# A change to a kernel

A Trainium2 kernel in raw Bass. Each change is traced through the code before it is run; then its result is given, and at the end why.

## The inputs

The reference program's inputs, by name, type and shape:

~~~text
x: float32 [3125, 128]
src: int32 [100000]
dst: int32 [100000]
edge_type_4: int32 [100000]
edge_weight: float32 [100000]
L0_gnn_W1w: float32 [128, 128]
L0_gnn_W1b: float32 [128]
L0_gnn_U1w: float32 [128, 128]
L0_gnn_U1b: float32 [128]
L0_gnn_W2w: float32 [128, 128]
L0_gnn_W2b: float32 [128]
L0_gnn_U2w: float32 [128, 128]
L0_gnn_U2b: float32 [128]
L0_gnn_W3w: float32 [128, 128]
L0_gnn_W3b: float32 [128]
L0_gnn_U3w: float32 [128, 128]
L0_gnn_U3b: float32 [128]
L0_gnn_bn_g: float32 [128]
L0_gnn_bn_b: float32 [128]
L0_gnn_m_w0: float32 [128, 128]
L0_gnn_m_b0: float32 [128]
L0_gnn_m_bng: float32 [128]
L0_gnn_m_bnb: float32 [128]
L0_gnn_m_w1: float32 [128, 128]
L0_gnn_m_b1: float32 [128]
L1_gnn_W: float32 [4, 128, 128]
L1_gnn_attn_src: float32 [4, 4, 32]
L1_gnn_attn_dst: float32 [4, 4, 32]
L1_gnn_bias: float32 [128]
L1_gnn_ln_gamma: float32 [128]
L1_gnn_ln_beta: float32 [128]
L2_gnn_q_w: float32 [128, 128]
L2_gnn_q_b: float32 [128]
L2_gnn_k_w: float32 [128, 128]
L2_gnn_v_w: float32 [128, 128]
L2_gnn_out_w: float32 [128, 128]
L2_gnn_out_b: float32 [128]
L2_gnn_g1: float32 [128]
L2_gnn_b1: float32 [128]
L2_gnn_lin1_w: float32 [512, 128]
L2_gnn_lin1_b: float32 [512]
L2_gnn_lin2_w: float32 [128, 512]
L2_gnn_lin2_b: float32 [128]
L2_gnn_g2: float32 [128]
L2_gnn_b2: float32 [128]
L3_gnn_Wm: float32 [257, 128]
L3_gnn_bm: float32 [128]
L3_gnn_W1: float32 [256, 128]
L3_gnn_b1: float32 [128]
L3_gnn_W2: float32 [128, 128]
L3_gnn_b2: float32 [128]
~~~

## The kernel

This version passes the check below. Parts that the changes do not touch are left out, as marked.

~~~python
from contextlib import ExitStack, contextmanager
import concourse.bass as bass
from concourse import mybir
F32 = mybir.dt.float32
F16 = mybir.dt.float16
BF16 = mybir.dt.bfloat16
I32 = mybir.dt.int32
ALU = mybir.AluOpType
ACT = mybir.ActivationFunctionType
AX = mybir.AxisListType
P = 128
N, D, E = 3125, 128, 100000
NB = -(-N // P)
NP = NB * P
TAIL = N - (NB - 1) * P
HALF = 14
BODY = 2 * HALF
TURNS = 28
T = BODY * TURNS
EP = P * T
LAST = E - (P - 1) * T
assert EP >= E and 0 < LAST <= T
# ... lines 23 to 25 left out
assert T == LOOPS * RING * HALF
# ... lines 27 to 31 left out
POOLED = BODY - PLACED
PAIRS = PLACED // 2
HOTS = 4
TABS = 4
SLOT = 132
HALF_N = N // 2
# ... lines 38 to 43 stand in the diff
H2, D2 = 8, 16
FF = 4
R1 = REL * D + 2 * RH
R2 = D + 2 * H2
HS = D + H1
# ... lines 49 to 65 left out
def spread(ap, axis, shape):
    return ap.unsqueeze(axis).broadcast_to(shape)
def hold(eng, sem, value):
    eng.wait_ge(sem, value)
    eng.nop(nofuse=True)
# ... lines 71 to 73 left out
    def sem(name):
        sems.append(nc.alloc_semaphore(f"{of}_{name}"))
        return sems[-1]
# ... lines 77 to 79 left out
def lanes(rows):
    return rows[0:EP, :].rearrange("(p t) f -> p t f", p=P)
def allocate(nc, ctx):
# ... lines 83 to 85 left out
    def dram(name, shape, dt=F32):
        return nc.dram_tensor(name, shape, dt, kind="Internal").ap()
    m.src = sb("src", [P, T + AHEAD], I32)
    m.src_rel = sb("src_rel", [P, T + AHEAD], I32)
    m.val = sb("val", [P, T])
    m.keep = sb("keep", [P, T + BODY])
    m.reset = sb("reset", [P, T + BODY])
# ... lines 93 to 102 left out
    m.ident = sb("ident", [P, P])
# ... lines 104 to 111 left out
    m.rows = sb("rows", [P, len(ROWS), D])
    m.w_rel = sb("w_rel", [P, REL, D])
    m.w3 = sb("w3", [P, 5, D])
    m.edge_w = sb("edge_w", [P, D])
    m.lane_end = sb("lane_end", [P, R1])
    m.order_w = sb("order_w", [P, 1])
    m.order_top = sb("order_top", [P, 1])
# ... lines 119 to 125 stand in the diff
    m.rows1 = dram("rows1", [EP + 1 + P, R1])
    m.rows2 = dram("rows2", [EP + 1 + P, R2])
    m.rows3 = dram("rows3", [EP + 1 + P, D])
    m.table1 = dram("table1", [NP * REL, HS])
    m.dst1 = dram("dst1", [NP, RH])
    m.query2 = dram("query2", [NP, D])
    m.table2 = dram("table2", [NP, 2 * D])
    m.table3 = dram("table3", [NP, D])
    return m
class Arena:
    def __init__(self, m):
        self.m, self.at = m, 0
    def __call__(self, *shape, dt=F32):
# ... lines 139 to 141 left out
        words = n if dt not in (BF16, F16) else -(-n // 2)
# ... lines 143 to 152 left out
def setup_phase(nc, m, I):
    with phase(nc, "setup_phase") as sem:
        A = Arena(m)
# ... lines 156 to 166 left out
        iota = A(P, dt=BF16)
# ... lines 168 to 174 left out
        deg, tot, incl, end1, tmp, ones_nb = (A(NB) for _ in range(6))
        count, firstf, whole = A(1), A(1), A(1)
        zeros = A(BODY * D)
# ... lines 178 to 184 stand in the diff
        const = sem("constants_made")
        l_dst, l_edge, l_x, l_prev = sem("dst_loaded"), sem("edges_loaded"), sem("x_loaded"), sem("prev_loaded")
# ... lines 187 to 190 left out
        hot_made = [sem(f"hot_made{h}") for h in range(2)]
# ... lines 192 to 195 left out
        l_src, srcf_made = sem("src_loaded"), sem("src_as_float")
        src_done, src_kept, src_stored = sem("src_turned"), sem("src_kept"), sem("src_stored")
        ids_made = sem("node_ids_made")
        ps = m.psum
        WGROUPS = SLOTS // 4
        (S_DSTF, S_LOI, S_HII, S_LO, S_HI, S_PREV) = range(1, 7)
        with nc.Block() as block:
            @block.gpsimd
            def _(eng):
                eng.memset(zeros, 0.0).then_inc(const, 1)
                eng.iota(iota_i, [[1, P]], base=0, channel_multiplier=0).then_inc(const, 1)
                eng.memset(nul, 0.0).then_inc(const, 1)
                eng.memset(m.ones[:, :], 1.0).then_inc(const, 1)
                eng.wait_ge(const, 4)
                eng.affine_select(out=m.ident[:, :], in_=m.ones[:, :], compare_op=ALU.is_equal, fill=0.0, base=0,
                                  pattern=[[-1, P]], channel_multiplier=1).then_inc(const, 1)
                eng.affine_select(out=m.lower[:, :], in_=m.ones[:, :], compare_op=ALU.is_gt, fill=0.0, base=0,
                                  pattern=[[-1, P]], channel_multiplier=1).then_inc(const, 1)
                eng.affine_select(out=m.tri[:, :], in_=m.ones[:, :], compare_op=ALU.is_ge, fill=0.0, base=0,
                                  pattern=[[1, P]], channel_multiplier=-1).then_inc(const, 1)
                eng.iota(spare_start, [[P, NB]], base=EP, channel_multiplier=1,
                         allow_small_or_imprecise_dtypes=True).then_inc(const, 1)
                eng.iota(m.spare[:, :], [[1, 1]], base=NP, channel_multiplier=1,
                         allow_small_or_imprecise_dtypes=True).then_inc(const, 1)
                eng.iota(spare_row, [[1, 1]], base=EP + 1, channel_multiplier=1,
                         allow_small_or_imprecise_dtypes=True).then_inc(const, 1)
                eng.iota(lane_base, [[1, 1]], base=-1, channel_multiplier=T,
                         allow_small_or_imprecise_dtypes=True).then_inc(const, 1)
# ... lines 224 to 232 stand in the diff
                eng.wait_ge(l_x, 32)
                eng.wait_ge(zeroed, 16 * ZEROS)
                eng.wait_ge(prep, S_START)
                for b in range(NB):
                    eng.indirect_dma_start(out=m.seg_rows[:, :],
                                           out_offset=bass.IndirectOffsetOnAxis(ap=m.start[:, b:b + 1], axis=0),
                                           in_=m.xN[:, b, :], in_offset=None).then_inc(scattered, 16)
                eng.wait_ge(scattered, 16 * NB)
            @block.sync
            def _(eng):
                eng.wait_ge(fixed, 6)
                for tile, name, s in ((dst, "dst", l_dst), (m.src[:, 0:T], "src", l_src),
                                      (typ, "edge_type_4", l_edge), (m.val[:, :], "edge_weight", l_edge)):
                    eng.dma_start(tile[0:112, :], I[name][0:112 * T].rearrange("(p t) -> p t", t=T)).then_inc(s, 16)
                    eng.dma_start(tile[112:127, :], I[name][112 * T:127 * T].rearrange("(p t) -> p t", t=T)).then_inc(s, 16)
                    eng.dma_start(tile[127:128, 0:LAST], I[name][127 * T:E].rearrange("(p t) -> p t", p=1)).then_inc(s, 16)
                eng.dma_start(prev_last[1:P, :], I["dst"][0:(P - 1) * T].rearrange("(p t) -> p t", t=T)[:, T - 1:T],
# ... lines 250 to 256 stand in the diff
                for rows, width in ((m.rows1, R1), (m.rows2, R2), (m.rows3, D)):
                    eng.dma_start(rows[EP + 1:EP + 1 + P, :], zeros[:, 0:width]).then_inc(zeroed, 16)
                eng.wait_ge(src_kept, 2)
                eng.dma_start(m.src_lanes[0:T, :].rearrange("(b p) l -> p b l", p=SRCB), turned_src[0:SRCB]).then_inc(src_stored, 16)
                eng.wait_ge(src_stored, 16)
            @block.scalar
            def _(eng):
# ... lines 264 to 267 left out
                eng.wait_ge(const, 1)
                eng.wait_ge(l_dst, 48)
                with eng.Fori(0, TURNS) as i:
                    eng.dma_start(lanes(m.seg_rows)[:, bass.ds(i * BODY, BODY), :].rearrange("p t f -> p (t f)"), zeros).then_inc(zeroed, 16)
# ... lines 272 to 274 left out
                for r, name in enumerate(ROWS):
                    eng.dma_start(m.rows[:, r, :], I[name].partition_broadcast(P)).then_inc(l_small, 16)
                eng.dma_start(m.w_rel[:, :, :], I["L1_gnn_W"].rearrange("r i o -> i r o")).then_inc(l_small, 16)
                for k, (name, at) in enumerate((("L3_gnn_Wm", 0), ("L3_gnn_Wm", D), ("L3_gnn_W1", 0), ("L3_gnn_W1", D), ("L3_gnn_W2", 0))):
                    eng.dma_start(m.w3[:, k, :], I[name][at:at + D, :]).then_inc(l_small, 16)
                eng.dma_start(m.edge_w[:, :], I["L3_gnn_Wm"][2 * D, :].partition_broadcast(P)).then_inc(l_small, 16)
# ... lines 281 to 286 stand in the diff
                                   ACT.Copy).then_inc(src_kept, 1)
                for g in range(WGROUPS):
                    eng.wait_ge(wt_done, g + 1)
                    eng.activation(m.wt[:, 4 * g:4 * g + 4, :], ps[:, g, :].rearrange("p (a b) -> p a b", b=P), ACT.Copy).then_inc(wt_kept, 1)
                for k, (c, w) in enumerate(CHUNKS):
                    eng.wait_ge(xt_done, k + 1)
                    eng.activation(m.xT[:, c:c + w], ps[:, k % 2, 0:w], ACT.Copy).then_inc(xt_kept, 1)
                eng.wait_ge(l_small, 16 * SMALL)
                eng.wait_ge(zeroed, 16 * ZEROS)
                for j in range(TABS):
                    eng.dma_start(m.tabs[j][0:NP, :].rearrange("(p r) f -> p (r f)", p=P), zeros[:, 0:NB * D]).then_inc(tabs_zeroed, 16)
# ... lines 298 to 304 stand in the diff
                with eng.Fori(0, TURNS) as i:
                    for h in range(2):
                        eng.wait_ge(hot_made[h], 2 * i + 2)
# ... lines 308 to 312 left out
                eng.wait_ge(prep, S_DEG)
                eng.matmul(ps[:, 6, 0:NB], m.tri[:, :], deg, start=True, stop=True)
# ... lines 315 to 323 stand in the diff
                for g in range(WGROUPS):
                    for k in range(4):
                        t = eng.transpose(ps[:, g, k * P:k * P + P], w_nat[:, 4 * g + k, :], m.ident[:, :])
                    t.then_inc(wt_done, 1)
                eng.wait_ge(l_x, 32)
                for k, (c, w) in enumerate(CHUNKS):
# ... lines 330 to 332 left out
                    for b in range(w // P):
                        t = eng.transpose(ps[:, k % 2, b * P:b * P + P], m.xN[:, c // P + b, :], m.ident[:, :])
                    t.then_inc(xt_done, 1)
            @block.vector
            def _(eng):
                eng.memset(dst[96:P, LAST:T], NP - 1).then_inc(fixed, 1)
                eng.memset(m.src[:, LAST:T + AHEAD], 0).then_inc(fixed, 1)
                eng.memset(typ[96:P, LAST:T], 0).then_inc(fixed, 1)
                eng.memset(m.val[96:P, LAST:T], 0.0).then_inc(fixed, 1)
# ... lines 342 to 346 left out
                eng.tensor_scalar(hi_i, dst, 7, None, ALU.logical_shift_right).then_inc(prep, 1)
                eng.wait_ge(prep, S_LOI)
# ... lines 349 to 355 stand in the diff
                eng.wait_ge(prep, S_PREV)
                with eng.Fori(0, TURNS) as i:
                    for h in range(2):
                        eng.wait_ge(hot_free[h], i + 1)
                        eng.tensor_tensor(hot_lo[h], spread(iota, 1, [P, HALF, P]),
                                          spread(lo[:, bass.ds(i * BODY + h * HALF, HALF)], 2, [P, HALF, P]), ALU.is_equal).then_inc(hot_made[h], 1)
                        eng.tensor_tensor(hot_hi[h], spread(iota[:, 0:NB], 1, [P, HALF, NB]),
                                          spread(hi[:, bass.ds(i * BODY + h * HALF, HALF)], 2, [P, HALF, NB]), ALU.is_equal).then_inc(hot_made[h], 1)
# ... lines 364 to 371 left out
                assert step(eng.tensor_copy(deg, ps[:, 7, 0:NB])) == S_DEG
# ... lines 373 to 410 left out
SRCB = 112
# ... lines 412 to 414 left out
ZEROS = TURNS + 6
# ... lines 416 to 423 left out
def layer0_edges(nc, m, I):
    with phase(nc, "layer0_edges") as sem:
        A = Arena(m)
        xr = [A(HALF, D) for _ in range(2)]
# ... lines 428 to 434 stand in the diff
        hot = [A(N + 1, dt=BF16)[:, 0:N] for _ in range(HOTS)]
        marks = A(3, BODY)
        old_marks = A(3, BODY)
        vals = A(BODY)
        keeps = A(BODY)
# ... lines 440 to 442 left out
        assert A.at <= ARENA - HALF_N - 1
        ps = m.psum
        sums = ps[:, 7, 0:GROUP * SLOT].rearrange("p (k c) -> p k c", c=SLOT)
        first = sem("lane_first_row")
        landed = [sem(f"x_rows_landed{h}") for h in range(2)]
        keys_in = [sem(f"keys_landed{h}") for h in range(2)]
        carried = sem("x_carried")
        staged = sem("marks_staged")
        vals_staged = sem("weights_staged")
        weighed = sem("x_weighed")
        high_made, rest_made = sem("high_parts"), sem("rests")
        mid_made, low_made = sem("middle_parts"), sem("low_parts")
        eq_made = sem("eq_made")
        hot_made = sem("one_hots_made")
        put = sem("columns_placed")
# ... lines 458 to 465 left out
        def rows_free(i, g):
            return i * POOLED + pooled(g) + len(grouped(g)) + TABS
        with nc.Block() as block:
            @block.sync
            def _(eng):
                def load(h, t):
                    eng.dma_start(xr[h], lanes(m.seg_rows)[:, t, :]).then_inc(landed[h], 16)
                def load_keys(h, t):
                    eng.dma_start(keys[h], m.src_lanes[t, :].rearrange("t l -> (t l)").partition_broadcast(P)).then_inc(keys_in[h], 16)
# ... lines 475 to 497 left out
            def _(eng):
                eng.indirect_dma_start(out=xr[1][:, HALF - 1, :], out_offset=None, in_=I["x"],
                                       in_offset=bass.IndirectOffsetOnAxis(ap=m.lane_first[:, 0:1], axis=0)).then_inc(first, 16)
# ... lines 501 to 517 left out
            def _(eng):
# ... lines 519 to 539 left out
                def rest(i, q):
                    eng.wait_ge(high_made, i * PAIRS + q + 1)
                    x = xp[q % PAIRS]
                    eng.tensor_tensor(x, x, high[q % PAIRS], ALU.subtract).then_inc(rest_made, 1)
                def lowest(i, q):
                    eng.wait_ge(mid_made, i * PAIRS + q + 1)
                    eng.tensor_tensor(low[q % PAIRS], xp[q % PAIRS], mid[q % PAIRS], ALU.subtract).then_inc(low_made, 1)
                def one_hot(i, n):
                    of, s = (old_marks, placed(n + GROUPS)) if n < 0 else (marks, placed(n))
                    eng.wait_ge(put, i * PLACED + n + 1 + PLACED - HOTS)
                    eng.tensor_scalar(hot[n % HOTS], m.node_ids, of[:, CENTRED, s:s + 1], None, ALU.is_equal).then_inc(hot_made, 1)
                def group(i, g, started):
                    h = g // PER_HALF
                    if g % PER_HALF == 0:
                        eng.wait_ge(landed[h], 16 * i + 16)
                    for s in grouped(g) + [placed(g)]:
                        j = s % HALF
                        prev = xr[h][:, j - 1, :] if j else xr[1 - h][:, HALF - 1, :]
                        eng.wait_ge(carried, i * BODY + s + 1)
                        eng.scalar_tensor_tensor(out=xr[h][:, j, :], in0=prev, scalar=keeps[:, s:s + 1], in1=xr[h][:, j, :],
                                                 op0=ALU.mult, op1=ALU.add).then_inc(carried, 1)
                    eng.wait_ge(keys_in[h], 16 * i + 16)
# ... lines 562 to 568 stand in the diff
                    if started or q >= 0:
                        if g % 2:
                            lowest(i, q)
                        else:
                            rest(i, q)
                    if started or g >= HOT_LAG:
                        one_hot(i, g - HOT_LAG)
                def turn(i, started):
                    eng.wait_ge(carried, i * BODY + 1)
                    if started:
                        hold(eng, ranked, (i * GROUPS - NAME_LAG) * 2 + 1)
                        hold(eng, hot_made, i * PLACED - HOT_LAG)
                        eng.tensor_copy(old_marks, marks).then_inc(staged, 1)
                    else:
                        eng.engine_nop().then_inc(staged, 1)
                    eng.wait_ge(staged, 5 * i + 1)
                    eng.tensor_copy(keeps, m.keep[:, bass.ds(i * BODY, BODY)]).then_inc(staged, 1)
                    eng.tensor_copy(marks[:, SRC, :], m.src[:, bass.ds(i * BODY, BODY)]).then_inc(staged, 1)
# ... lines 587 to 595 left out
                last = TURNS - 1
# ... lines 597 to 674 left out
TAB_TILES = 4
class Steps:
    def __init__(self, eng, sem, start=0):
        self.eng, self.sem, self.n = eng, sem, start
    def put(self, ins):
        ins.then_inc(self.sem, 1)
        self.n += 1
    def wait(self):
        self.eng.wait_ge(self.sem, self.n)
    def then(self, ins):
        self.put(ins)
        self.wait()
# ... lines 687 to 690 left out
        for late, stage in reversed(list(enumerate(stages))):
            if stage and 0 <= step - late < len(CHUNKS):
                stage(step - late)
def layer0_nodes(nc, m, I):
    with phase(nc, "layer0_nodes") as sem:
        A = Arena(m)
# ... lines 697 to 701 left out
        bias = A(3)
# ... lines 703 to 712 left out
        tab = [A(REL, HS) for _ in range(TAB_TILES)]
        ps = m.psum
# ... lines 715 to 743 left out
        stored = [sem(f"table_stored{k}") for k in range(TAB_TILES)]
        ed_stored, scattered = sem("dst_scores_stored"), sem("dst_scores_scattered")
        NCH = len(CHUNKS)
        with nc.Block() as block:
# ... lines 748 to 764 left out
            def _(eng):
                for b in range(NB):
                    eng.wait_ge(ed_made, b + 1)
                    eng.indirect_dma_start(out=m.seg_dst, out_offset=bass.IndirectOffsetOnAxis(ap=m.start[:, b:b + 1], axis=0),
                                           in_=ed[:, b, :], in_offset=None).then_inc(scattered, 16)
                eng.wait_ge(scattered, 16 * NB)
# ... lines 771 to 836 left out
            def _(eng):
# ... lines 838 to 869 left out
                def turned(k):
# ... lines 871 to 953 left out
class LoopSteps(Steps):
    def __init__(self, eng, sem, before):
        Steps.__init__(self, eng, sem)
        self.before = before
    def wait(self):
        self.eng.wait_ge(self.sem, self.before + self.n)
FLOOR = -1e28
COLS = HALF + 1
# ... lines 962 to 971 left out
    return eng.scalar_tensor_tensor(out=gap, in0=top, scalar=FLOOR, in1=e, op0=ALU.max, op1=ALU.subtract)
# ... lines 973 to 978 left out
def layer1_edges(nc, m, I):
    with phase(nc, "layer1_edges") as sem:
        A = Arena(m)
        states = A(2 * HALF * R1)
        rows = [states[:, h * HALF * R1:(h + 1) * HALF * R1].rearrange("p (t f) -> p t f", f=R1) for h in range(2)]
# ... lines 984 to 986 left out
        feat = [A(HALF, HS) for _ in range(RING - 1)]
        W = HALF * HS
# ... lines 989 to 999 left out
        resets = [A(RH * COLS + 1) for _ in range(2)]
        hot = [A(HALF, REL) for _ in range(2)]
        idx = [A(HALF, dt=I32) for _ in range(RING)]
# ... lines 1003 to 1006 left out
        scored, weighed, summed = sem("score_steps"), sem("weight_steps"), sem("sum_steps")
        exped, hot_made, masked, filled = sem("exponentials"), sem("relations_staged"), sem("features_apart"), sem("state_columns_filled")
        marks, kept = sem("resets_staged"), sem("keeps_staged")
        staged = [sem(f"indices_staged{k}") for k in range(RING)]
        landed = [sem(f"features_landed{k}") for k in range(RING)]
        stored, rows_free = sem("states_stored"), sem("states_free")
        def nth(i, k):
            return i * RING + k
        def half(i, k):
            return (i + k // RING, k % RING)
# ... lines 1017 to 1028 left out
            def _(eng):
                for c in range(2):
                    eng.dma_start(ed_all[:, c * T // 2:(c + 1) * T // 2, :], lanes(m.seg_dst)[:, c * T // 2:(c + 1) * T // 2, :]).then_inc(ed_in[c], 16)
                with eng.Fori(0, LOOPS) as i:
                    for k in range(RING):
                        hold(eng, summed, sums_before(i, k) + SUMS1)
                        hold(eng, filled, 2 * nth(i, k) + 4)
                        eng.dma_start(lanes(m.rows1)[:, edges(i, k), :], rows[k % 2]).then_inc(stored, 16)
                        hold(eng, stored, 16 * RING * i + 16 * k + 16)
                        eng.nop().then_inc(rows_free, 1)
            @block.gpsimd
            def _(eng):
                eng.indirect_dma_start(out=ed_first, out_offset=None, in_=m.dst1,
                                       in_offset=bass.IndirectOffsetOnAxis(ap=m.lane_first[:, 0:1], axis=0)).then_inc(ed_first_in, 16)
                with eng.Fori(0, LOOPS) as i:
                    for k in range(RING):
                        hold(eng, staged[k], i + 1)
                        hold(eng, masked, masked_before(i, k) - (RING - 1) * MASKED1)
                        hold(eng, weighed, weighed_before(i, k) - (RING - 1) * WEIGHED1)
                        for j in range(HALF):
                            eng.indirect_dma_start(out=feat[k][:, j, :], out_offset=None, in_=m.table1,
                                                   in_offset=bass.IndirectOffsetOnAxis(ap=idx[k][:, j:j + 1], axis=0)).then_inc(landed[k], 16)
# ... lines 1051 to 1196 left out
def carry_sums(nc, m, states, chunks, heads):
    with phase(nc, f"carry_sums_{heads}") as sem:
        A = Arena(m)
        W, C, H, DH = chunks * P, chunks, heads, P // heads
        R = W + 2 * C * H
# ... lines 1202 to 1204 left out
        add = [A(2, P) for _ in range(C)]
        row = A(R)
        new_max = A(C * H)
        dm = A(2, C * H)
        part = A(W + C * H)
        ps = m.psum
        row_in, fixed = sem("first_rows_landed"), sem("first_rows_fixed")
        vec = sem("vector_steps")
        wide_made, turned = sem("states_spread"), sem("states_turned")
# ... lines 1214 to 1221 left out
            def _(eng):
                eng.indirect_dma_start(out=row, out_offset=None, in_=states,
                                       in_offset=bass.IndirectOffsetOnAxis(ap=m.first_end[:, 0:1], axis=0)).then_inc(row_in, 16)
                eng.wait_ge(merged, 1)
                eng.indirect_dma_start(out=states, out_offset=bass.IndirectOffsetOnAxis(ap=m.first_fix[:, 0:1], axis=0),
                                       in_=row, in_offset=None).then_inc(fixed, 16)
                eng.wait_ge(fixed, 16)
            @block.tensor
            def _(eng):
                for c in range(C):
                    eng.wait_ge(wide_made, c + 1)
                    for k in range(3):
                        t = eng.transpose(ps[:, c, k * P:(k + 1) * P], wide[c][:, k, :], m.ident[:, :])
                    t.then_inc(turned, 1)
                for c in range(C):
                    eng.wait_ge(run_made, c + 1)
                    for k in range(3):
                        t = eng.transpose(ps[:, 4 + c, k * P:(k + 1) * P], run[c][:, k, 0:P], m.ident[:, :])
                    t.then_inc(back, 1)
            @block.scalar
            def _(eng):
                for c in range(C):
                    eng.wait_ge(exps_of, c + 1)
                    eng.activation(ex[c], ex[c], ACT.Exp).then_inc(exped, 1)
                eng.wait_ge(merge_of, 1)
                eng.activation(dm, dm, ACT.Exp).then_inc(merge_exp, 1)
# ... lines 1248 to 1303 left out
        A = Arena(m)
# ... lines 1305 to 1314 left out
        ps = m.psum
# ... lines 1316 to 1330 left out
        stored = [sem(f"keys_values_stored{k}") for k in range(2)]
# ... lines 1332 to 1334 left out
            def _(eng):
                for k in range(NCH):
                    for b in range(*blocks(k)):
                        eng.indirect_dma_start(out=st[:, b, :], out_offset=None, in_=m.rows1,
                                               in_offset=bass.IndirectOffsetOnAxis(ap=m.end[:, b:b + 1], axis=0)).then_inc(state_in[k], 16)
                for b in range(NB):
                    eng.wait_ge(q_made, b // 4 + 1)
                    eng.indirect_dma_start(out=m.seg_rows, out_offset=bass.IndirectOffsetOnAxis(ap=m.start[:, b:b + 1], axis=0),
                                           in_=q2[:, b, :], in_offset=None).then_inc(scattered, 16)
                eng.wait_ge(scattered, 16 * NB)
            @block.sync
            def _(eng):
                for k in range(NCH):
                    b0, b1 = blocks(k)
                    eng.wait_ge(kv_made, 2 * k + 2)
                    eng.dma_start(m.table2.rearrange("(b p) f -> p b f", p=P)[:, b0:b1, :], kv[k % 2][:, 0:b1 - b0, :]).then_inc(stored[k % 2], 16)
                eng.wait_ge(q_made, NCH)
                eng.dma_start(m.query2.rearrange("(b p) f -> p b f", p=P), q2[:, :, :]).then_inc(q_stored, 16)
                eng.wait_ge(q_stored, 16)
                for k in range(2):
                    eng.wait_ge(stored[k], 16 * len(range(k, NCH, 2)))
# ... lines 1356 to 1465 left out
def layer2_edges(nc, m, I):
    with phase(nc, "layer2_edges") as sem:
        A = Arena(m)
        kv = [A(HALF, 2 * D) for _ in range(RING)]
        q = [A(HALF, D) for _ in range(RING)]
        rows = [A(HALF, R2) for _ in range(2)]
# ... lines 1472 to 1479 left out
        resets = [A(H2 * COLS + 1) for _ in range(2)]
        idx = [A(HALF, dt=I32) for _ in range(RING)]
# ... lines 1482 to 1487 left out
        marks, kept = sem("resets_staged"), sem("keeps_staged")
        staged = [sem(f"indices_staged{k}") for k in range(RING)]
        landed = [sem(f"keys_values_landed{k}") for k in range(RING)]
        free = [sem(f"keys_values_used{k}") for k in range(RING)]
        stored, rows_free = sem("states_stored"), sem("states_free")
# ... lines 1493 to 1500 left out
        with nc.Block() as block:
# ... lines 1502 to 1520 left out
            def _(eng):
                eng.indirect_dma_start(out=q[RING - 1][:, HALF - 1, :], out_offset=None, in_=m.query2,
                                       in_offset=bass.IndirectOffsetOnAxis(ap=m.lane_first[:, 0:1], axis=0)).then_inc(q_first, 16)
                with eng.Fori(0, LOOPS) as i:
                    for k in range(RING):
                        hold(eng, staged[k], i + 1)
                        hold(eng, free[k], i + 1)
                        for j in range(HALF):
                            eng.indirect_dma_start(out=kv[k][:, j, :], out_offset=None, in_=m.table2,
                                                   in_offset=bass.IndirectOffsetOnAxis(ap=idx[k][:, j:j + 1], axis=0)).then_inc(landed[k], 16)
# ... lines 1531 to 1556 left out
            def _(eng):
# ... lines 1558 to 1571 left out
                def half(i, k):
                    return (i + k // RING, k % RING)
# ... lines 1574 to 1591 left out
                def add_up(i, k, scores=True, carries=True):
                    v = LoopSteps(eng, summed, sums_before(i, k))
                    h = k % 2
                    row, before = rows[h], rows[1 - h][:, HALF - 1, :]
# ... lines 1596 to 1627 left out
def layer2_nodes(nc, m, I):
    with phase(nc, "layer2_nodes") as sem:
        A = Arena(m)
# ... lines 1631 to 1647 left out
        ps = m.psum
# ... lines 1649 to 1668 left out
        stored = [sem(f"table_stored{k}") for k in range(2)]
        with nc.Block() as block:
            @block.gpsimd
            def _(eng):
                for k in range(NCH):
                    for b in range(*blocks(k)):
                        eng.indirect_dma_start(out=st[:, b, :], out_offset=None, in_=m.rows2,
                                               in_offset=bass.IndirectOffsetOnAxis(ap=m.end[:, b:b + 1], axis=0)).then_inc(state_in[k], 16)
            @block.sync
            def _(eng):
                for k in range(NCH):
                    b0, b1 = blocks(k)
                    eng.dma_start(q[:, b0:b1, :], m.query2.rearrange("(b p) f -> p b f", p=P)[:, b0:b1, :]).then_inc(own_in[k], 16)
                    eng.dma_start(kvn[:, b0:b1, :], m.table2.rearrange("(b p) f -> p b f", p=P)[:, b0:b1, :]).then_inc(own_in[k], 16)
                for k, (at, n) in enumerate(CHUNKS):
                    eng.wait_ge(t_made, k + 1)
                    eng.dma_start(m.table3.rearrange("(b p) f -> p b f", p=P)[:, at // P:(at + n) // P, :], out2(out, k, n)).then_inc(stored[k % 2], 16)
                for k in range(2):
                    eng.wait_ge(stored[k], 16 * len(range(k, NCH, 2)))
# ... lines 1688 to 1747 left out
            def _(eng):
# ... lines 1749 to 1777 left out
                def turned(k):
# ... lines 1779 to 1789 left out
            def _(eng):
# ... lines 1791 to 1856 left out
                def outputs(k):
# ... lines 1858 to 1863 left out
                    v.wait()
                    for b in range(b0, b1):
                        v.put(eng.bn_aggr(mv_n[:, b, :], st_n[:, b, :]))
                    v.wait()
                    eng.engine_nop().then_inc(varn, 1)
                def norm_behind(k):
# ... lines 1870 to 1872 left out
                    for b in range(b0, b1):
                        v.put(eng.tensor_scalar(m.xN[:, b, :], y[:, b, :], mv_n[:, b, 0:1], sd_n[:, b:b + 1], ALU.subtract, ALU.mult))
                    v.wait()
                    eng.engine_nop().then_inc(x_made, 1)
# ... lines 1877 to 1954 stand in the diff
        A = Arena(m)
        lane_max = A(P + 1)
        row = A(D)
# ... lines 1958 to 1964 left out
        ps = m.psum
        def r(name):
            return m.rows[:, ROWS.index(name), :]
# ... lines 1968 to 1975 left out
        with nc.Block() as block:
            @block.gpsimd
            def _(eng):
                eng.indirect_dma_start(out=row, out_offset=None, in_=m.rows3,
                                       in_offset=bass.IndirectOffsetOnAxis(ap=m.first_end[:, 0:1], axis=0)).then_inc(row_in, 16)
                eng.wait_ge(merged, 1)
                eng.indirect_dma_start(out=m.rows3, out_offset=bass.IndirectOffsetOnAxis(ap=m.first_fix[:, 0:1], axis=0),
                                       in_=row, in_offset=None).then_inc(fixed, 16)
                eng.wait_ge(fixed, 16)
                for k in range(NCH):
                    for b in range(*blocks(k)):
                        eng.indirect_dma_start(out=agg[:, b, :], out_offset=None, in_=m.rows3,
                                               in_offset=bass.IndirectOffsetOnAxis(ap=m.end[:, b:b + 1], axis=0)).then_inc(agg_in[k], 16)
            @block.sync
            def _(eng):
                for k in range(NCH):
                    b0, b1 = blocks(k)
                    eng.wait_ge(x_made, k + 1)
                    if b1 < NB:
                        eng.dma_start(result[b0 * P:b1 * P, :].rearrange("(b p) f -> p b f", p=P), m.xN[:, b0:b1, :]).then_inc(out_done, 16)
                    else:
                        eng.dma_start(result[b0 * P:N, :], m.xN[0:TAIL, b0, :]).then_inc(out_done, 16)
                eng.wait_ge(out_done, 16 * NCH)
# ... lines 1999 to 2032 left out
            def _(eng):
                b1 = COLUMNS.index("L3_gnn_b1")
                def turned(k):
# ... lines 2036 to 2042 left out
                def root(k):
                    first, last = blocks(k)
# ... lines 2045 to 2119 left out
    arrays, I, outs = {}, {}, []
# ... lines 2121 to 2123 left out
        I[name] = nc.dram_tensor(f"in_{name}_dram", a.shape, _mybir.dt.from_np(a.dtype), kind="ExternalInput").ap()
# ... lines 2125 to 2131 left out
~~~

## The check

Each version is built for the chip and then run in the instruction-level simulator with its race detector on. The run must end, and the outputs must be finite and agree with the reference within bounds. A version can fail by a data race, a semaphore race, a deadlock, NaN or inf, wrong values, a read of memory that it has not written, or a refusal by the build. The simulator fills memory that was never written with NaN and refuses most reads of bytes that still belong to an earlier tile.

## Change 1, to the kernel above

~~~diff
--- before.py
+++ after.py
@@ -38,6 +38,8 @@
 DEEP = 4
 NAME_LAG, HOT_LAG, PLACE_LAG = 2, 3, 4
 SRC, CENTRED, TO_SPARE = range(3)
+FOUND = 5
+BATCH = FOUND * P
 assert PLACED % HOTS == 0 and GROUPS % DEEP == 0 and POOLED % TABS == 0 and sum(SIZES) + PER_HALF == HALF and N == 2 * HALF_N + 1
 REL, H1, D1 = 4, 4, 32
 RH = REL * H1
@@ -119,7 +121,7 @@
     m.arena = sb("arena", [P, ARENA])
     m.psum = ctx.enter_context(nc.psum_tensor("psum", [P, 8, 512], F32))
     m.node_ids = m.arena[:, ARENA - HALF_N - 1:ARENA].bitcast(F16)[:, 0:N]
-    m.src_lanes = dram("src_lanes", [T, P])
+    m.src_lanes = dram("src_lanes", [T, P], F16)
     m.seg_rows = dram("seg_rows", [EP + NP, D])
     m.seg_dst = dram("seg_dst", [EP + NP, RH])
     m.tabs = [dram(f"tab{j}", [NP + P, D]) for j in range(TABS)]
@@ -178,7 +180,9 @@
         neutral = A(R1 + D)
         w_nat = A(SLOTS, P)
         srcf = A(T)
-        turned_src = A(T // SRCB, P)
+        src_c = A(T)
+        centre = A(1)
+        turned_src = A(T // SRCB, P, dt=F16)
         order_i = A(2, dt=I32)
         ids = A(N)
         fixed = sem("fixed_parts_set")
@@ -224,9 +228,10 @@
                 eng.memset(m.eps[:, :], EPS).then_inc(const, 1)
                 eng.memset(ones_nb, 1.0).then_inc(const, 1)
                 eng.memset(neutral[:, 0:R1], 0.0).then_inc(const, 1)
+                eng.memset(centre, float(-HALF_N)).then_inc(const, 1)
                 eng.iota(order_i[:, 0:1], [[1, 1]], base=127 + 63, channel_multiplier=-1).then_inc(const, 1)
                 eng.iota(order_i[:, 1:2], [[1, 1]], base=127 - 63, channel_multiplier=1).then_inc(const, 1)
-                eng.wait_ge(const, 16)
+                eng.wait_ge(const, 17)
                 eng.memset(neutral[:, R1 - RH:R1 + D], -BIG).then_inc(const, 1)
                 eng.iota(ids, [[1, N]], base=-HALF_N, channel_multiplier=0,
                          allow_small_or_imprecise_dtypes=True).then_inc(ids_made, 1)
@@ -250,7 +255,7 @@
                               allow_slow_non_contiguous=True).then_inc(l_prev, 16)
                 eng.dma_start(m.xN[:, 0:NB - 1, :], I["x"][0:(NB - 1) * P, :].rearrange("(b p) f -> p b f", p=P)).then_inc(l_x, 16)
                 eng.dma_start(m.xN[0:TAIL, NB - 1, :], I["x"][(NB - 1) * P:N, :]).then_inc(l_x, 16)
-                eng.wait_ge(const, 17)
+                eng.wait_ge(const, 18)
                 eng.dma_start(m.rows1[EP:EP + 1, :], neutral[0:1, 0:R1]).then_inc(zeroed, 16)
                 eng.dma_start(m.rows2[EP:EP + 1, :], neutral[0:1, R1 - RH - D - H2:R1 - RH + H2]).then_inc(zeroed, 16)
                 eng.dma_start(m.rows3[EP:EP + 1, :], neutral[0:1, R1:R1 + D]).then_inc(zeroed, 16)
@@ -281,6 +286,8 @@
                 eng.wait_ge(l_src, 48)
                 eng.wait_ge(fixed, 6)
                 eng.activation(srcf, m.src[:, 0:T], ACT.Copy).then_inc(srcf_made, 1)
+                eng.wait_ge(const, 18)
+                eng.activation(src_c, m.src[:, 0:T], ACT.Identity, bias=centre).then_inc(srcf_made, 1)
                 eng.wait_ge(src_done, 1)
                 for k, n in enumerate((4, T // SRCB - 4)):
                     eng.activation(turned_src[0:SRCB, 4 * k:4 * k + n, :], ps[0:SRCB, 3 + k, 0:n * P].rearrange("p (a b) -> p a b", b=P),
@@ -298,7 +305,7 @@
                 eng.wait_ge(tabs_zeroed, 16 * TABS)
             @block.tensor
             def _(eng):
-                eng.wait_ge(const, 17)
+                eng.wait_ge(const, 18)
                 eng.matmul(ps[:, 7, 0:NB], nul, nul[:, 0:NB], start=True, stop=False)
                 for h in range(2):
                     eng.nop().then_inc(hot_free[h], 1)
@@ -315,9 +322,9 @@
                 eng.matmul(ps[:, 6, 64:64 + NB], m.ones[:, :], deg, start=True, stop=True).then_inc(cum_done, 1)
                 eng.wait_ge(prep, S_WHOLE)
                 eng.matmul(ps[:, 5, 0:P], whole.broadcast_to([P, P]), m.ident[:, :], start=True, stop=True).then_inc(whole_done, 1)
-                eng.wait_ge(srcf_made, 1)
+                eng.wait_ge(srcf_made, 2)
                 for b in range(T // SRCB):
-                    t = eng.transpose(ps[0:SRCB, 3 + b // 4, (b % 4) * P:(b % 4) * P + P], srcf[:, b * SRCB:(b + 1) * SRCB], m.ident[:, :])
+                    t = eng.transpose(ps[0:SRCB, 3 + b // 4, (b % 4) * P:(b % 4) * P + P], src_c[:, b * SRCB:(b + 1) * SRCB], m.ident[:, :])
                 t.then_inc(src_done, 1)
                 eng.wait_ge(src_kept, 2)
                 eng.wait_ge(l_w, 16 * (len(TRANSPOSED) + 2))
@@ -349,7 +356,7 @@
                 eng.tensor_copy(lo, lo_i).then_inc(prep, 1)
                 eng.wait_ge(prep, S_HII)
                 eng.tensor_copy(hi, hi_i).then_inc(prep, 1)
-                eng.wait_ge(const, 17)
+                eng.wait_ge(const, 18)
                 eng.tensor_scalar(m.order_w[:, :].bitcast(I32), order_i[:, 0:1], 23, None, ALU.logical_shift_left)
                 eng.tensor_scalar(m.order_top[:, :].bitcast(I32), order_i[:, 1:2], 23, None, ALU.logical_shift_left)
                 eng.tensor_copy(iota, iota_i).then_inc(prep, 1)
@@ -428,7 +435,7 @@
         xv = [A(GROUP, SLOT) for _ in range(DEEP)]
         xp = [A(2, D) for _ in range(PAIRS)]
         high, mid, low = ([A(2, D, dt=BF16) for _ in range(PAIRS)] for _ in range(3))
-        keys = [A(HALF, P) for _ in range(2)]
+        keys = [A(HALF, P, dt=F16) for _ in range(2)]
         eq = [A(GROUP, P) for _ in range(DEEP)]
         rows = [A(GROUP, SLOT) for _ in range(GROUPS)]
         idx = [A(GROUP, dt=I32) for _ in range(GROUPS)]
@@ -562,7 +569,7 @@
                     eng.wait_ge(summed, i * GROUPS + g + 1)
                     at, k = grouped(g)[0], len(grouped(g))
                     eng.tensor_tensor(eq[g % DEEP][:, 0:k, :], keys[h][:, at % HALF:at % HALF + k, :],
-                                      spread(marks[:, SRC, at:at + k], 2, [P, k, P]), ALU.is_equal).then_inc(eq_made, 1)
+                                      spread(marks[:, CENTRED, at:at + k], 2, [P, k, P]), ALU.is_equal).then_inc(eq_made, 1)
                     if started or g >= NAME_LAG:
                         name_rows(i, g - NAME_LAG)
                     q = g // 2 - 1
@@ -1877,78 +1884,172 @@
                 in_turns((outputs, None, norm_behind))
 def out2(out, k, n):
     return out[:, k % 2, 0:n // P, :]
-PER_TURN3 = 2 * 2 * HALF + 3
 def layer3_edges(nc, m, I):
     with phase(nc, "layer3_edges") as sem:
         A = Arena(m)
         feat = [A(HALF, D) for _ in range(2)]
+        msg = A(HALF, D)
         rows = [A(HALF, D) for _ in range(2)]
+        tab = A(NB, D)
+        parts = [A(NB, D, dt=BF16) for _ in range(3)]
+        keys = A(BATCH, dt=F16)
+        hot = [A(BATCH, dt=BF16) for _ in range(NB)]
+        turned_rows = A(BATCH)
         resets, vals = A(BODY), A(BODY)
         idx = [A(HALF, dt=I32) for _ in range(2)]
+        block_ids = A(NB)
+        ps = m.psum
+        found = ps[:, 0:2, :].rearrange("p a c -> p (a c)")[:, 0:BATCH]
+        rows_found = ps[:, 2:4, :].rearrange("p a (k f) -> p (a k) f", f=D)[:, 0:FOUND, :]
+        CHOPS = [(c, min(512, BATCH - c)) for c in range(0, BATCH, 512)]
         begun = sem("states_begun")
-        steps = sem("edge_steps")
+        ids_made = sem("block_ids_made")
+        tab_in = [sem(f"table_landed{k}") for k in range(2)]
+        high_made, rest_made, mid_made, low_made = sem("high_parts"), sem("rests"), sem("middle_parts"), sem("low_parts")
+        keys_in, hot_made, hot_used = sem("keys_landed"), sem("one_hots_made"), sem("one_hots_used")
+        evicted, turned = sem("rows_evicted"), sem("rows_turned")
+        marked = sem("marks_staged")
+        weighed, scanned = sem("messages_made"), sem("maxima_made")
         staged = [sem(f"indices_staged{h}") for h in range(2)]
         landed = [sem(f"rows_landed{h}") for h in range(2)]
-        free = [sem(f"rows_used{h}") for h in range(2)]
         stored = [sem(f"states_stored{h}") for h in range(2)]
-        rows_free = [sem(f"states_free{h}") for h in range(2)]
+        TAB_HALF = [(0, NB // 2), (NB // 2, NB)]
         with nc.Block() as block:
             @block.sync
             def _(eng):
-                with eng.Fori(0, TURNS) as i:
+                for k, (a, b) in enumerate(TAB_HALF):
+                    eng.dma_start(tab[:, a:b, :], m.table3.rearrange("(b p) f -> p b f", p=P)[:, a:b, :]).then_inc(tab_in[k], 16)
+                def load_keys(t):
+                    eng.dma_start(keys, m.src_lanes[t, :].rearrange("t l -> (t l)").partition_broadcast(P)).then_inc(keys_in, 16)
+                def store(i, h):
+                    hold(eng, scanned, i * BODY + (h + 1) * HALF + 1)
+                    eng.dma_start(lanes(m.rows3)[:, bass.ds(i * BODY + h * HALF, HALF), :], rows[h]).then_inc(stored[h], 16)
+                load_keys(bass.ds(BODY + BODY - FOUND, FOUND))
+                for h in range(2):
+                    store(0, h)
+                with eng.Fori(1, TURNS - 1) as i:
+                    hold(eng, hot_made, i * NB)
+                    load_keys(bass.ds(i * BODY + 2 * BODY - FOUND, FOUND))
                     for h in range(2):
-                        hold(eng, steps, i * PER_TURN3 + 3 + (h + 1) * 2 * HALF)
-                        eng.dma_start(lanes(m.rows3)[:, bass.ds(i * BODY + h * HALF, HALF), :], rows[h]).then_inc(stored[h], 16)
-                        hold(eng, stored[h], 16 * i + 16)
-                        eng.nop().then_inc(rows_free[h], 1)
+                        store(i, h)
+                for h in range(2):
+                    store(TURNS - 1, h)
+                for h in range(2):
+                    eng.wait_ge(stored[h], 16 * TURNS)
             @block.gpsimd
             def _(eng):
-                with eng.Fori(0, TURNS) as i:
-                    for h in range(2):
-                        hold(eng, staged[h], i + 1)
-                        hold(eng, free[h], i + 1)
-                        for j in range(HALF):
-                            eng.indirect_dma_start(out=feat[h][:, j, :], out_offset=None, in_=m.table3,
-                                                   in_offset=bass.IndirectOffsetOnAxis(ap=idx[h][:, j:j + 1], axis=0)).then_inc(landed[h], 16)
+                eng.iota(block_ids, [[P, NB]], base=-HALF_N, channel_multiplier=1,
+                         allow_small_or_imprecise_dtypes=True).then_inc(ids_made, 1)
+                def gather(i, h, n):
+                    hold(eng, staged[h], i + 1)
+                    for j in range(n):
+                        eng.indirect_dma_start(out=feat[h][:, j, :], out_offset=None, in_=m.table3,
+                                               in_offset=bass.IndirectOffsetOnAxis(ap=idx[h][:, j:j + 1], axis=0)).then_inc(landed[h], 16)
+                for h in range(2):
+                    gather(0, h, HALF)
+                with eng.Fori(1, TURNS) as i:
+                    hold(eng, weighed, i * BODY - HALF + 1)
+                    gather(i, 0, HALF)
+                    hold(eng, weighed, i * BODY + 1)
+                    gather(i, 1, HALF - FOUND)
             @block.scalar
             def _(eng):
                 for h in range(2):
                     eng.activation(idx[h], m.src[:, h * HALF:(h + 1) * HALF], ACT.Copy).then_inc(staged[h], 1)
-                with eng.Fori(0, TURNS) as i:
-                    for h in range(2):
-                        hold(eng, landed[h], 16 * HALF * (i + 1))
-                        eng.activation(idx[h], m.src[:, bass.ds(i * BODY + BODY + h * HALF, HALF)], ACT.Copy).then_inc(staged[h], 1)
+                for k, (a, b) in enumerate(TAB_HALF):
+                    eng.wait_ge(tab_in[k], 16)
+                    eng.activation(parts[0][:, a:b, :], tab[:, a:b, :], ACT.Copy).then_inc(high_made, 1)
+                for k, (a, b) in enumerate(TAB_HALF):
+                    eng.wait_ge(rest_made, k + 1)
+                    eng.activation(parts[1][:, a:b, :], tab[:, a:b, :], ACT.Copy).then_inc(mid_made, 1)
+                def stage(i, h, before):
+                    hold(eng, landed[h], 16 * before)
+                    eng.activation(idx[h], m.src[:, bass.ds(i * BODY + BODY + h * HALF, HALF)], ACT.Copy).then_inc(staged[h], 1)
+                stage(0, 0, HALF)
+                stage(0, 1, HALF)
+                with eng.Fori(1, TURNS) as i:
+                    stage(i, 0, i * HALF + HALF)
+                    eng.wait_ge(hot_used, i * NB + NB)
+                    eng.wait_ge(turned, i)
+                    eng.activation(turned_rows, found, ACT.Copy).then_inc(evicted, 1)
+                    stage(i, 1, i * (HALF - FOUND) + HALF)
+            @block.tensor
+            def _(eng):
+                eng.wait_ge(low_made, 2)
+                eng.nop().then_inc(turned, 1)
+                eng.nop().then_inc(hot_used, NB)
+                with eng.Fori(1, TURNS) as i:
+                    for b in range(NB):
+                        eng.wait_ge(hot_made, i * NB - NB + b + 1)
+                        for p, part in enumerate(parts):
+                            for c, w in CHOPS:
+                                t = eng.matmul(found[:, c:c + w], part[:, b, :], hot[b][:, c:c + w], start=(b == 0 and p == 0),
+                                               stop=(b == NB - 1 and p == 2))
+                        t.then_inc(hot_used, 1)
+                    eng.wait_ge(evicted, i)
+                    eng.wait_ge(weighed, i * BODY + 1)
+                    for k in range(FOUND):
+                        t = eng.transpose(rows_found[:, k, :], turned_rows[:, k * P:(k + 1) * P], m.ident[:, :])
+                    t.then_inc(turned, 1)
             @block.vector
             def _(eng):
-                for h in range(2):
-                    eng.engine_nop().then_inc(free[h], 1)
-                    eng.engine_nop().then_inc(rows_free[h], 1)
                 f = Steps(eng, begun)
                 f.then(eng.memset(rows[1][:, HALF - 1, :], -BIG))
-                eng.engine_nop().then_inc(steps, 1)
-                with eng.Fori(0, TURNS) as i:
-                    v = LoopSteps(eng, steps, i * PER_TURN3 + 1)
-                    v.wait()
+                eng.engine_nop().then_inc(weighed, 1)
+                eng.engine_nop().then_inc(scanned, 1)
+                eng.wait_ge(scanned, 1)
+                def split():
+                    for k, (a, b) in enumerate(TAB_HALF):
+                        eng.wait_ge(high_made, k + 1)
+                        eng.tensor_tensor(tab[:, a:b, :], tab[:, a:b, :], parts[0][:, a:b, :], ALU.subtract).then_inc(rest_made, 1)
+                    for k, (a, b) in enumerate(TAB_HALF):
+                        eng.wait_ge(mid_made, k + 1)
+                        eng.tensor_tensor(parts[2][:, a:b, :], tab[:, a:b, :], parts[1][:, a:b, :], ALU.subtract).then_inc(low_made, 1)
+                def one_hot(k, b):
+                    eng.wait_ge(keys_in, 16 * k)
+                    eng.wait_ge(hot_used, k * NB - NB + b + 1)
+                    eng.tensor_scalar(hot[b], keys, block_ids[:, b:b + 1], None, ALU.is_equal).then_inc(hot_made, 1)
+                def stage(i):
+                    eng.wait_ge(scanned, i * BODY + 1)
                     eng.nop(nofuse=True)
-                    v.put(eng.tensor_copy(resets, m.reset[:, bass.ds(i * BODY, BODY)]))
-                    v.put(eng.tensor_copy(vals, m.val[:, bass.ds(i * BODY, BODY)]))
-                    v.wait()
-                    for h in range(2):
-                        eng.wait_ge(landed[h], 16 * HALF * (i + 1))
-                        for j in range(HALF):
-                            s = h * HALF + j
-                            v.put(eng.scalar_tensor_tensor(out=feat[h][:, j, :], in0=m.edge_w[:, :], scalar=vals[:, s:s + 1],
-                                                           in1=feat[h][:, j, :], op0=ALU.mult, op1=ALU.add))
-                        v.wait()
-                        eng.wait_ge(rows_free[h], i + 1)
-                        for j in range(HALF):
-                            s = h * HALF + j
-                            v.then(eng.scalar_tensor_tensor(out=rows[h][:, j, :], in0=rows[h][:, j - 1, :] if j else rows[1 - h][:, HALF - 1, :],
-                                                            scalar=resets[:, s:s + 1], in1=feat[h][:, j, :], op0=ALU.add, op1=ALU.max))
-                        assert v.n == 2 + (h + 1) * 2 * HALF
-                        eng.nop(nofuse=True).then_inc(free[h], 1)
-                    v.put(eng.engine_nop())
-                eng.wait_ge(steps, TURNS * PER_TURN3 + 1)
+                    eng.tensor_copy(resets, m.reset[:, bass.ds(i * BODY, BODY)]).then_inc(marked, 1)
+                    eng.tensor_copy(vals, m.val[:, bass.ds(i * BODY, BODY)]).then_inc(marked, 1)
+                    eng.wait_ge(marked, 2 * i + 2)
+                def half(i, h, n, before, hots):
+                    eng.wait_ge(landed[h], 16 * before)
+                    eng.wait_ge(scanned, i * BODY + h * HALF + 1)
+                    for j in range(HALF):
+                        s = h * HALF + j
+                        if j == n:
+                            eng.wait_ge(turned, i + 1)
+                        row = feat[h][:, j, :] if j < n else rows_found[:, j - n, :]
+                        eng.scalar_tensor_tensor(out=msg[:, j, :], in0=m.edge_w[:, :], scalar=vals[:, s:s + 1],
+                                                 in1=row, op0=ALU.mult, op1=ALU.add).then_inc(weighed, 1)
+                        if j < len(hots):
+                            one_hot(*hots[j])
+                    eng.wait_ge(weighed, i * BODY + (h + 1) * HALF + 1)
+                    for j in range(HALF):
+                        s = h * HALF + j
+                        eng.wait_ge(scanned, i * BODY + s + 1)
+                        if j == 0 and not (isinstance(i, int) and i == 0):
+                            eng.wait_ge(stored[h], 16 * i)
+                        eng.scalar_tensor_tensor(out=rows[h][:, j, :], in0=rows[h][:, j - 1, :] if j else rows[1 - h][:, HALF - 1, :],
+                                                 scalar=resets[:, s:s + 1], in1=msg[:, j, :], op0=ALU.add, op1=ALU.max).then_inc(scanned, 1)
+                EARLY = HALF - 1
+                stage(0)
+                half(0, 0, HALF, HALF, [])
+                split()
+                eng.wait_ge(ids_made, 1)
+                half(0, 1, HALF, HALF, [(1, b) for b in range(EARLY)])
+                with eng.Fori(1, TURNS - 1) as i:
+                    stage(i)
+                    half(i, 0, HALF, i * HALF + HALF, [(i, b) for b in range(EARLY, NB)])
+                    half(i, 1, HALF - FOUND, i * (HALF - FOUND) + HALF, [(i + 1, b) for b in range(EARLY)])
+                last = TURNS - 1
+                stage(last)
+                half(last, 0, HALF, last * HALF + HALF, [(last, b) for b in range(EARLY, NB)])
+                half(last, 1, HALF - FOUND, last * (HALF - FOUND) + HALF, [])
+                eng.wait_ge(scanned, TURNS * BODY + 1)
                 f.then(eng.tensor_copy(m.lane_end[:, 0:D], rows[1][:, HALF - 1, :]))
 def layer3_nodes(nc, m, I, result):
     with phase(nc, "layer3_nodes") as sem:
~~~

### Trace

1. The hunks in order.
 - Constants: `FOUND = 5`, `BATCH = 640`.
 - `m.src_lanes` becomes F16.
 - Setup: new `src_c`, `centre`; `turned_src` becomes F16.
 - gpsimd: one more memset on `const`, and the self-wait goes from 16 to 17.
 - sync, tensor and vector: `const` waits go from 17 to 18.
 - scalar: an Identity activation with a bias, and a second `srcf_made`.
 - tensor: waits `srcf_made` 2 and transposes `src_c`.
 - Layer 0: `keys` is F16, and `eq` compares with `marks[:, CENTRED]`.
 - Layer 3: rewritten. Five of 28 rows a turn come from one-hot matmuls (banks 0-1) and transposes (banks 2-3), with new semaphores `keys_in`, `hot_made`, `hot_used`, `evicted`, `turned`, `weighed`, `scanned`, `marked`.

2. `const`. One memset joins the 16 increments before the self-wait, giving 17. The `-BIG` memset makes 18. Every printed 17 on another engine became 18. The scalar wait for 18 precedes the read of `centre`. No printed gpsimd line before that memset waits for the scalar engine, so no cycle arises.

3. `src_c`. It reads `m.src[:, 0:T]` after `l_src` 48 and `fixed` 6, so the pads are set. ScalarE converts int32 and adds a [P,1] bias. The result lies within ±1562, exact in F16 (integers up to 2048). The PE waits for `srcf_made` 2 and transposes fp32 with an fp32 identity. The eviction converts to F16, and both DMAs are F16 to F16. The arena grows by 784 + 1 - 448 = 337 words in this phase, which is small.

4. Layer 0 comparison. Is CENTRED the same quantity as the keys? `one_hot` compares CENTRED with the F16 `m.node_ids`, and `ids` has `base=-HALF_N`, so both are src - 1562. Is CENTRED written before the first `eq` of a turn? The `staged` count has five increments a turn; the remaining stagings and their wait are in lines left out. The printed lines do not settle it. They show nothing in the wrong order either.

5. Layer 3 arena, in words: `feat` 3584, `msg` 1792, `rows` 3584, `tab` 3200, `parts` 4800, `keys` 320, `hot` 25*320 = 8000, `turned_rows` 640, small ones 109; total 26029. Layer 1 puts `states` alone at 2*14*544 = 15232, with further tiles above it. The limit is not printed, so no fit is proved, but nothing indicates an overflow.

6. Matmul shapes. `part[:, b, :]` is [128 nodes, 128 features] bf16 and `hot[b][:, c:c+w]` is [128 nodes, w] bf16, so `found` is [features, 640]. Chops are 512 in bank 0 and 128 in bank 1. Each chop starts at b=0, p=0 in its own bank, so neither start clears the other's bits. The Trainium skill's PSUM page gives one bank per matmul and a bank-wide clear, and both are respected. Transposes k=0..3 fill bank 2 and k=4 bank 3.

7. Values. Keys equal src - 1562; `block_ids[p,b]` = p + 128b - 1562, matching the `(b p)` layout of `tab`. High, middle and low bf16 parts rebuild fp32 closely. Could a NaN in rows 3125..3199 of `table3` multiply a zero? Those rows now enter every product. They come from the same block-wide node pipeline, so it is likely that a NaN there would already spread to real nodes. Empty nodes read the neutral rows stored at `EP`, which are finite. The deciding fills are partly left out, but the existing arithmetic requires finite pads.

8. Key indices. The first load takes rows 51..55, the last five of turn 1 (28..55). Loop i loads 28i+51..28i+55, the last five of turn i+1; i=26 gives 779..783, within 784. There are 27 loads for turns 1..27. In half 1, n=9, so j=9..13 uses k=0..4: aligned.

9. Overwrite of `keys`. Load i+1 holds `hot_made` ≥ 25i. Turn 0 makes (1,0..12); turn 1 half 0 makes (1,13..24), reaching 25. Then (2,b) waits `keys_in` 32. Sync reaches that load after `scanned` 29, the end of turn 0. Only one load is ever in flight, so 16k has one meaning.

10. Start-up cycle? PE waits `low_made` 2, and vector reaches `split()` after `half(0, 0, ...)`, which needs only gathers started by the first `staged`. Scalar makes the high parts, waits `rest_made`, makes the middle parts, then stages. All progress. `hot_used` becomes 25 by `eng.nop().then_inc(hot_used, NB)`, so (1,b) needing b+1 passes. An increment of 25 by a nop is unusual; the skill says compute semaphores step by 1 but names no refusal of more.

11. Middle turn, i=10. Vector half 0 makes (10,13..24); each waits for `hot_used` ≥ 225+b+1, already met by turn 9's matmuls. PE finishes, `hot_used` = 275, scalar waits 10*25+25 = 275 and `turned` ≥ 10, and evicts. PE waits `evicted` 10 and `weighed` 281, the whole of turn 9. It transposes, and `turned` = 11. Vector at j=9 waits for 11. Before that wait it makes (11,0..8), needing `keys_in` 176 and `hot_used` 250+b+1; sync loaded after `hot_made` 250, and the matmuls depend on nothing later. No cycle.

12. PSUM order. The next matmul into banks 0-1 follows `evicted`; the next transpose into banks 2-3 follows `weighed`, which covers every vector read. Last turn: `turned` 28 is awaited. The `scalar_tensor_tensor` has one PSUM input, which is legal.

13. Gathers. Turn i half 0 holds `weighed` 28i-13, the end of half 0 of turn i-1; half 1 holds 28i+1. `landed[1]` reaches 16*(9i+14): i=1 gives 368 = 224+144. Scalar overwrites `idx` only at these totals. `staged[h]` ≥ i+1 is supplied one turn ahead. The final staging reads from column 784 into the `AHEAD` part, as the replaced loop did.

14. Vector chains and stores. `msg` is rewritten after `scanned` covers its readers; each scan waits for its predecessor; `vals` follows completed `weighed`; `marked` 2i+2 covers both copies. Rewriting `rows[h]` waits `stored[h]` ≥ 16i, while store i holds the matching `scanned`. Vector's final `scanned` 785 precedes `lane_end`. In `split`, the rest is read again only after `mid_made`, which follows `rest_made`.

15. No failure follows from the printed lines. The riskiest new access is the vector read of `rows_found` in banks 2-3 against the next transpose; it is closed by `eng.wait_ge(weighed, i * BODY + 1)` and `eng.wait_ge(turned, i + 1)`. Residual doubts are the unseen CENTRED wait, the nop increment of 25 and the unseen arena limit. The forecast is a pass.

Verdict before the run: it passes the check (chance of passing: 77 in 100).

### Result

The version passed the check. It also gave the right result on a Trainium2 chip.

## Why change 1 passed

A near version failed with a data race:

~~~text
RaceCondition: Single-core race (core 0)
WRITE(arena) without proper synchronization with prior op READ(arena) which is DVE instruction #6859, but this WRITE is only synchronized with DVE instructions through #6858. The current op is SDMA packets on SWDGE queue 0 (qPoolDynamic) engines 0,1,2,3,4,5,6,7,8,9,10,11,12,13,14,15 (#2328 on engine 0).
[cut]
~~~

From that version to this one:

~~~diff
--- before.py
+++ after.py
@@ -1949,7 +1949,7 @@
                     gather(0, h, HALF)
                 with eng.Fori(1, TURNS) as i:
-                    hold(eng, weighed, i * BODY - HALF)
+                    hold(eng, weighed, i * BODY - HALF + 1)
                     gather(i, 0, HALF)
-                    hold(eng, weighed, i * BODY)
+                    hold(eng, weighed, i * BODY + 1)
                     gather(i, 1, HALF - FOUND)
             @block.scalar
@@ -1988,5 +1988,5 @@
                         t.then_inc(hot_used, 1)
                     eng.wait_ge(evicted, i)
-                    eng.wait_ge(weighed, i * BODY)
+                    eng.wait_ge(weighed, i * BODY + 1)
                     for k in range(FOUND):
                         t = eng.transpose(rows_found[:, k, :], turned_rows[:, k * P:(k + 1) * P], m.ident[:, :])
~~~

`weighed` starts at 1 from an `engine_nop` and gains 1 for each of the 28 message operations of a turn. When it reaches 28i-13, all 14 reads of `feat[0]` in turn i-1 have finished. The gather that overwrites `feat[0]` holds exactly that: `hold(eng, weighed, i * BODY - HALF + 1)`.

The near version held `i * BODY - HALF`, which is 28i-14. The read of `feat[0][:, 13, :]` could then still be running while the DMA wrote that row. The message fits: a SWDGE write to `arena` covers the vector instructions only through #6858 and races with the read by #6859, one operation short. It names the arena rather than the tile, so row 13 of `feat[0]` is the likely pair. The `feat[1]` hold of that version was also one short, but at 28i only the operation for j=13 is missing, and gathers into `feat[1]` from turn 1 on write j=0..8, so that hold alone covers their readers (not run alone).

The rule comes from the code's count and the message: a wait that releases a buffer by its readers' own count must include the last reader's increment, and here the initial 1 belongs to no reader.

The same offset in `eng.wait_ge(weighed, i * BODY + 1)` on the tensor engine covers the last vector read of `rows_found`.

The trace in hindsight. The forecast was right. Step 13 decided it: 28i-13 is the end of half 0 of turn i-1, and 28i+1 the end of that turn; both recount. Step 15 called the `rows_found` read the riskiest, while the near version's message concerns the gather that step 13 closed. Step 7's "would already spread to real nodes" is a guess: the fills and `m.end` are left out, and the replaced layer 3 only gathered single rows. Steps 4 and 5 rested on left-out lines. The result settles the wait for CENTRED, the arena limit, finite pad rows and, by both the simulator and the chip run, the nop that increments by 25.

To carry over. When a semaphore begins with an extra increment and releases a buffer to a gather or a transpose, add that increment to every release count and check that the count includes the last reader of the exact rows rewritten.
